# A change to a kernel

A Trainium2 kernel in raw Bass. Each change is traced through the code before it is run; then its result is given, and at the end why.

## The inputs

The reference program's inputs, by name, type and shape:

~~~text
x: float32 [3125, 256]
src: int32 [100000]
dst: int32 [100000]
edge_attr_128: float32 [100000, 128]
edge_weight: float32 [100000]
edge_weight_n2: float32 [100000]
L0_gnn_W1: float32 [256, 256]
L0_gnn_W2: float32 [256, 256]
L1_gnn_Wn: float32 [256, 256]
L1_gnn_bn: float32 [256]
L1_gnn_We: float32 [256, 128]
L1_gnn_be: float32 [256]
L1_gnn_attn: float32 [1, 1, 256]
L2_gnn_gamma: float32 [256]
L2_gnn_beta: float32 [256]
L2_gnn_W_in: float32 [256, 256]
L2_gnn_b_in: float32 [256]
L2_gnn_W_out: float32 [256, 256]
L2_gnn_b_out: float32 [256]
L2_gnn_W_x2i: float32 [512, 512]
L2_gnn_b_x2i: float32 [512]
L2_gnn_W_h2h: float32 [256, 512]
L3_gnn_W_conv: float32 [256, 128]
L3_gnn_b_conv: float32 [128]
L3_gnn_W_lin: float32 [128, 64]
L3_gnn_b_lin: float32 [64]
L3_gnn_W_dec1: float32 [64, 128]
L3_gnn_b_dec1: float32 [128]
L3_gnn_W_dec2: float32 [128, 256]
L3_gnn_b_dec2: float32 [256]
~~~

## The kernel

This version passes the check below. Parts that the changes do not touch are left out, as marked.

~~~python
import concourse.bass as bass
from concourse import mybir
from contextlib import ExitStack
fp32 = mybir.dt.float32
bf16 = mybir.dt.bfloat16
i32 = mybir.dt.int32
fp32r = mybir.dt.float32r
ALU = mybir.AluOpType
ACT = mybir.ActivationFunctionType
AX = mybir.AxisListType
ds = bass.ds
N = 3125
# ... lines 13 to 15 left out
P = 125
NB = N // P
EC = E // P
L = 128
BUCKETS = NB * NB
HALF = NB // 5
G = 2 * HALF
RING = 4
PARTS = 5
W = G // PARTS
S = 128
NU = E // L + NB * HALF + 2 * NB
NG = -(-NU // 2)
NT = NG // RING + 1
NGA = (NT + 2) * RING
NUA = 2 * NGA
# ... lines 32 to 35 left out
SRC, DST, WIN, WOUT, EDGE, PAIRS = range(6)
# ... lines 37 to 50 left out
class Steps:
    def __init__(self, sems, unroll, amount=1, i0=0, head=0):
        self.sems, self.unroll, self.amount, self.i0, self.head = sems, unroll, amount, i0, head
# ... lines 54 to 64 left out
    def sem(self, j):
        return self.sems[j % len(self.sems)]
# ... lines 67 to 71 left out
    def freed(self, eng, i, j):
        eng.wait_ge(self.sem(j), self._count(i, j) * self.amount + self.head)
class Chain:
    def __init__(self, eng, sem, start=0):
        self.eng, self.sem, self.start, self.n = eng, sem, start, 0
# ... lines 77 to 83 left out
class Scope:
    def __init__(self, nc, ctx, tag):
        self.nc, self.ctx, self.tag = nc, ctx, tag
        self.sems = []
        self.regs = {}
    def sb(self, name, shape, dt=fp32):
        return self.ctx.enter_context(self.nc.sbuf_tensor(f"{self.tag}_{name}", shape, dt))
    def ps(self, name, shape, dt=fp32):
        return self.ctx.enter_context(self.nc.psum_tensor(f"{self.tag}_{name}", shape, dt))
    def sem(self, name):
        self.sems.append(self.ctx.enter_context(self.nc.semaphore(f"{self.tag}_{name}")))
        return self.sems[-1]
    def registers(self, eng, name):
        if (eng, name) not in self.regs:
            self.regs[eng, name] = [self.ctx.enter_context(eng.register(f"{self.tag}_{name}{n}")) for n in range(G)]
        return self.regs[eng, name]
    def steps(self, name, slots=2, unroll=5, amount=1, head=0):
        return Steps([self.sem(f"{name}{s}") for s in range(slots)], unroll, amount, head=head)
def clear_semaphores(nc, scope):
    with nc.Block() as block:
        @block.gpsimd
        def _(pool):
            numbers = sorted(sem.num for sem in scope.sems)
            first = [n for n in numbers if n - 1 not in numbers]
            last = [n for n in numbers if n + 1 not in numbers]
            for a, b in zip(first, last):
                pool.sem_clear(range(a, b + 1))
def load_rows(sp, rows, sem):
    for tile, vector in rows:
        sp.dma_start(tile[:, :], vector.partition_broadcast(P)).then_inc(sem, 16)
def group_range(eng, k, d):
    g0 = eng.value_load(k["group_start"][0:1, ds(d, 1)], min_val=0, max_val=NG - 1)
    g1 = eng.value_load(k["group_start"][0:1, ds(d + 1, 1)], min_val=1, max_val=NG)
    return g0, g1
def tiles_of(ps):
    return ps[0:P, 0:NB * TS].rearrange("p (s q) -> p s q", q=TS)
def turns_of(eng, k):
    return eng.value_load(k["group_start"][0:1, 30:31], min_val=1, max_val=NT)
def full_turns_of(eng, k):
    return eng.value_load(k["group_start"][0:1, 29:30], min_val=1, max_val=NT - 1)
def unit_turns_of(eng, k):
    return eng.value_load(k["group_start"][0:1, 28:29], min_val=1, max_val=NT)
class Offsets:
    def __init__(self, eng, s, name, table, most):
        self.eng, self.table, self.most = eng, table, most
        self.regs = s.registers(eng, name)[0:2]
    def load(self, g):
# ... lines 131 to 136 stand in the diff
                         skip_group_check=True)
class Ring:
    def __init__(self, s, parts):
        self.parts = parts
        self.buf = s.sb("ring", [L, RING, len(parts), G * S], bf16)
        self.landed = [s.sem(f"landed{r}") for r in range(RING)]
        self.arrived = s.sem("arrived")
        self.scope = s
    def on_sp(self, sp, k, read):
        hot = k["hot"]
        at = Offsets(sp, self.scope, "unit", k["unit_at"], NUA - 1)
        def load(j):
            for u, unit in enumerate(at.pair()):
                for n, part in enumerate(self.parts):
                    sp.dma_start(self.buf[:, j % RING, n, HALF * S * u:HALF * S * u + HALF * S],
                                 hot[part][ds(unit, 1), :, :].rearrange("o p n -> (o p) n")).then_inc(self.landed[j % RING], 16)
        n = 32 * len(self.parts)
        for j in range(RING - 1):
            at.load(j)
            load(j)
        sp.wait_ge(self.landed[0], n)
        sp.sem_inc(self.arrived, 1)
        with sp.Fori(0, full_turns_of(sp, k)) as i:
            for j in range(RING):
                g = RING * i + j
                sp.wait_ge(self.landed[(j + 1) % RING], n * (i + (j + 1) // RING) + n)
                sp.sem_inc(self.arrived, 1)
                at.load(g + RING - 1)
                for sem in read:
                    sp.wait_ge(sem, g + 1)
                load(j + RING - 1)
        full = full_turns_of(sp, k)
        for j in range(RING):
# ... lines 170 to 173 left out
            if j == 0:
                at.load(g + RING - 1)
                for sem in read:
                    sp.wait_ge(sem, g + 1)
                load(RING - 1)
# ... lines 179 to 185 left out
def phase_count(nc, k, src, dst, w_in, w_out, we, be, attn, A, B, X):
    ctx = ExitStack()
    with ctx:
# ... lines 189 to 219 left out
        stage = f["stage"]
# ... lines 221 to 223 left out
        with nc.Block() as block:
            @block.sync
            def _(sp):
# ... lines 227 to 245 left out
                fills = sp.value_load(k["group_start"][0:1, 31:32], min_val=1, max_val=NCA // w - FILLS)
# ... lines 247 to 251 left out
            def _(pool):
# ... lines 253 to 270 left out
                made(nc.gpsimd.memset(stage[:, :, PAIRS + 2:F], 0.0))
# ... lines 272 to 274 left out
            def _(dve):
# ... lines 276 to 328 left out
                grp, first, starts = f["grp"], f["first"], f["starts"]
# ... lines 330 to 333 left out
                chain(v.tensor_tensor(first[:, :], inc[:, :], most[:, :], ALU.subtract))
                dve.wait_ge(prefixed, 1)
                chain(v.tensor_copy(k["group_start"][0:1, 0:NB + 1], pK[0:1, 128:128 + NB + 1]))
                chain(v.tensor_scalar(turns[:, :], pK[0:1, 128 + NB:129 + NB], (RING + 1) / 2.0, 1.0 / RING, ALU.add, ALU.mult))
                chain(v.tensor_scalar(turns[:, :], turns[:, :], MAGIC, None, ALU.add))
                chain(v.tensor_scalar(k["group_start"][0:1, 30:31], turns[:, :], -MAGIC, None, ALU.add))
                chain(v.tensor_scalar(k["group_start"][0:1, 29:30], turns[:, :], -MAGIC, -1.0, ALU.add, ALU.add))
                chain(v.tensor_scalar(spare[:, 0:1], pK[0:1, 128 + NB:129 + NB], 2.0, FILL // 2 + 2.0 * RING + 2 - FILL * FILLS, ALU.mult, ALU.add))
                chain(v.tensor_scalar(spare[:, 0:1], spare[:, 0:1], 1.0 / FILL, MAGIC, ALU.mult, ALU.add))
                chain(v.tensor_scalar(k["group_start"][0:1, 31:32], spare[:, 0:1], -MAGIC, 1.0, ALU.add, ALU.max))
                chain(v.tensor_scalar(spare[:, 1:2], pK[0:1, 258:259], -3.5, 1.0 / UNROLL, ALU.add, ALU.mult))
                chain(v.tensor_scalar(spare[:, 1:2], spare[:, 1:2], MAGIC, None, ALU.add))
                chain(v.tensor_scalar(k["group_start"][0:1, 28:29], spare[:, 1:2], -MAGIC, 1.0, ALU.add, ALU.add))
# ... lines 347 to 349 left out
                chain(v.tensor_scalar(first[:, :], first[:, :], starts[:, 1:2], None, ALU.add))
                chain(v.tensor_scalar(f["base"][:, :].rearrange("d (f j) -> d f j", f=HALF),
                                      first[:, :].unsqueeze(2).to_broadcast([NB, HALF, HALF]), float(L), -float(L * MID), ALU.mult, ALU.add))
# ... lines 353 to 359 left out
            def _(act):
# ... lines 361 to 363 left out
                for t, field in ((2, DST), (3, SRC), (4, WIN), (5, WOUT)):
                    act.wait_ge(turned, t + 1)
                    s = 8 * (t % 2)
                    if field in (SRC, DST):
                        at = 2 * (PAIRS + field)
                        nc.scalar.copy(stage.bitcast(bf16)[:, :, at:at + 2].rearrange("p (g j) t -> p g j t", j=C),
                                       pT[0:P, s:s + 8, 0:GP].rearrange("p j g -> p g j").unsqueeze(3).to_broadcast([P, GP, C, 2]))
                    nc.scalar.copy(stage[:, :, field].rearrange("p (g j) -> p g j", j=C),
# ... lines 372 to 418 left out
def phase_front(nc, k, edge_attr, A, X, x, w1):
    ctx = ExitStack()
    with ctx:
        b = Scope(nc, ctx, "put")
        f = k["front"]
        stage, dblk, sblk, io25, iop = f["stage"], f["dblk"], f["sblk"], f["io25"], f["iop"]
# ... lines 425 to 448 left out
        acc, begun, starts = (af[0:NB, 1600 + 1000 * q:1600 + 1000 * q + w] for q, w in enumerate((NUA, NUA, NB * HALF + 1)))
# ... lines 450 to 459 left out
        counted, carried, negated, looked = (b.sem(n) for n in ("counted", "carried", "negated", "looked"))
        highs, lows, ranked, staged, added = (b.sem(n) for n in ("highs", "lows", "ranked", "staged", "added"))
# ... lines 462 to 465 left out
        hots, cast, kept, rights, outs, moved, passed = (
            b.sem(n) for n in ("hots", "cast", "kept", "rights", "outs", "moved", "passed"))
# ... lines 468 to 476 left out
        def blocks(eng, step):
            def bound(b):
                return eng.value_load(k["block_start"][0:1, ds(b, 1)], min_val=0, max_val=NU)
            def some(i, n):
                u0, u1 = bound(2 * HALF * i), bound(2 * HALF * i + 1)
                for m in range(n):
                    b = 2 * HALF * i + m
                    last = isinstance(b, int) and b == NB * HALF - 1
                    u0, u1 = u1, step(b, m, i, u0, u1, lambda: None if last else bound(b + 2) if m + 1 < n else None)
# ... lines 486 to 488 left out
        with nc.Block() as block:
# ... lines 490 to 538 left out
            def _(dve):
# ... lines 540 to 555 left out
                def edge_dot(i, u):
                    g, h = 4 * i + u, u % 2
                    dve.wait_ge(loaded[h], 32 * (2 * i + u // 2) + 32)
                    dve.wait_ge(staged, g - 3 + HEAD)
# ... lines 560 to 587 left out
                def turn(chain, i, first, last):
                    for u in range(4):
# ... lines 590 to 593 left out
                        if not (first and u == 0):
                            pick(chain, i - (u == 0), (u - 1) % 4)
                        if u == 1 and not first:
# ... lines 597 to 633 left out
                dve.wait_ge(staged, GP + HEAD)
                chain = Chain(dve, list_chain)
                iou, first = f["iou"], f["first"]
                firstv, bounds = f["firstv"], f["starts"]
                chain(v.tensor_scalar(firstv[:, :], first[:, :], bounds[:, 3:4], None, ALU.add))
# ... lines 639 to 644 left out
                chain(v.tensor_tensor(ended[:, :], ended[:, :], first[:, 0:1], ALU.add))
                chain(v.tensor_scalar(begun, iou[0:NB, :], ended[:, :], None, ALU.is_ge))
                chain(v.scalar_tensor_tensor(begun, iou[0:NB, :], first[:, 0:1], begun, ALU.is_ge, ALU.subtract))
                dve.sem_inc(needed, 1)
                chain(v.tensor_tensor(starts[:, 0:NB * HALF].rearrange("d (e f) -> d e f", f=HALF),
                                      first[:, :].unsqueeze(1).to_broadcast([NB, NB, HALF]),
# ... lines 651 to 677 left out
                with dve.Fori(0, unit_turns_of(dve, k)) as i:
                    for j in range(UNROLL):
# ... lines 680 to 687 left out
                        for t in (SRC, DST):
                            pair = words_in[:, j, :, :].bitcast(bf16)[:, :, 2 * (PAIRS + t):2 * (PAIRS + t) + 2]
                            ins = v.tensor_tensor(hot_of[:, h, t, :, 0:PW].rearrange("l c (n q) -> l c n q", q=2), steps,
                                                  pair.unsqueeze(2).to_broadcast([L, HALF, PW // 2, 2]), ALU.is_equal)
# ... lines 692 to 698 left out
                chain(v.tensor_scalar(ended[:, :], f["starts"][:, 3:4], first[:, 0:1], f["length"][:, :], ALU.add, ALU.add))
                chain(v.tensor_scalar(begun, iou[0:NB, :], ended[:, :], None, ALU.is_ge))
                chain(v.scalar_tensor_tensor(begun, iou[0:NB, :], firstv[:, 0:1], begun, ALU.is_ge, ALU.subtract))
                chain(v.tensor_tensor(ended[:, :], f["starts"][:, 3:4], f["starts"][:, 2:3], ALU.add))
                chain(v.scalar_tensor_tensor(begun, iou[0:NB, :], ended[:, :], begun, ALU.subtract, ALU.mult))
# ... lines 704 to 715 left out
            def _(act):
# ... lines 717 to 721 left out
                def low(i, u):
                    g, h = 4 * i + u, u % 2
                    act.wait_ge(negated, g + 1 + HEAD)
# ... lines 725 to 733 left out
                def put_logit(i, u):
# ... lines 735 to 740 left out
                    nc.scalar.activation(stage[:, ds(g * C, C), EDGE], dot[:, u, :], ACT.Identity, bias=f["becol"][:, :]
                                         ).then_inc(staged, 1)
                def turn(i, first):
                    for u in range(4):
                        high(i, u)
                        if not (first and u < 2):
# ... lines 747 to 749 left out
                        if not (first and u < 1):
                            rank(i - (u < 1), (u - 1) % 4, 0)
                for sem in (highs, lows, ranked, staged, added):
# ... lines 753 to 761 left out
                word_at = b.registers(act, "word_at")[0:1]
                def widen(u):
                    act.load(word_at, f["words_at"][0:1, ds(u, 1)])
# ... lines 765 to 768 left out
                    nc.scalar.copy(k["words"][:, ds(act.snap(word_at[0], min_val=0, max_val=NCW - HALF), HALF), :],
                                   words_in[:, ds(u % UNROLL, 1), :, :].rearrange("p a c (t f) -> p (a c) t f", f=4)[:, :, :, 0]
                                   ).then_inc(kept, 1)
                def evacuate(b, n, i, u1):
                    h, d, q = n % 2, b // HALF if isinstance(b, int) else 2 * i + n // HALF, n % HALF
# ... lines 774 to 777 left out
                    nc.scalar.copy(T[:, h, :, :], ps[:, 2048 * h:2048 * h + KINDS * HALF * TS].rearrange("p (t q) -> p t q", q=TS)[:, :, 0:P]
                                   ).then_inc(moved, 1)
                def store(b, n, i):
                    h, d, q = n % 2, b // HALF if isinstance(b, int) else 2 * i + n // HALF, n % HALF
                    act.wait_ge(moved, b + 1 + 2)
                    act.dma_start(k["counts"][ds(d, 1), :, q * PB * P:(q + 1) * PB * P].rearrange("o p n -> (o p) n"),
                                  T[:, h, 0:HALF, :].rearrange("p s q -> p (s q)")).then_inc(stored[h], 16)
                    act.dma_start(k["pair"][ds(d, 1), :, :, q * PB * P:(q + 1) * PB * P].rearrange("o t p n -> p (o t) n"),
                                  T[:, h, HALF:KINDS * HALF, :].rearrange("p (t s) q -> p t (s q)", t=2)).then_inc(stored[h], 16)
                act.wait_ge(tabled, 1)
                for sem, head in ((stored[0], 32), (stored[1], 32), (cast, SLOT), (moved, 2), (kept, UNROLL - AHEAD)):
                    act.sem_inc(sem, head)
                def step(b, n, i, u0, u1, following):
                    last = isinstance(b, int) and b == NB * HALF - 1
# ... lines 792 to 810 left out
            def _(pe):
# ... lines 812 to 831 left out
                def negate(i, u):
# ... lines 833 to 835 left out
                    t_.matmul(pC[h], minus[:, :], theirs[0:NB, h, :, P:P + NB], start=False, stop=False,
                              skip_group_check=True).then_inc(negated, 1)
# ... lines 838 to 847 left out
                def turn(i, first, last):
                    for u in range(4):
# ... lines 850 to 853 left out
                        if not (first and u == 0):
                            look(i - (u == 0), (u - 1) % 4)
                for sem in (counted, negated, looked):
# ... lines 857 to 870 left out
                for h in range(2):
                    t_.matmul(pN[0:1, h, 0:w], f["last"][:, :], begun[:, h * w:(h + 1) * w], start=True, stop=True).then_inc(rowed, 1)
                for h in range(2):
                    t_.matmul(pW[0:1, h, 0:w], f["starts"][:, 3:4], begun[:, h * w:(h + 1) * w], start=True, stop=True).then_inc(rowed, 1)
# ... lines 875 to 880 left out
                def step(b, n, i, u0, u1, following):
                    h = n % 2
                    tile = (lambda t, c, w=P: ps[:, 2048 * h + TS * (HALF * t + c):2048 * h + TS * (HALF * t + c) + w])
                    pe.wait_ge(moved, b + 1)
# ... lines 885 to 905 left out
                pe.wait_ge(moved, NB * HALF + 2)
                pe.wait_ge(inside, 1)
                for h in range(2):
                    t_.matmul(pU[0:1, h, 0:w], k["ones"][0:NB, 0:1], begun[:, h * w:(h + 1) * w], start=True, stop=True).then_inc(mapped, 1)
# ... lines 910 to 912 left out
            def _(pool):
                for g in range(GP):
                    i, h = g // 2, g % 2
                    pool.wait_ge(placed, 2 * (g // 2) + 2 + HEAD)
                    pool.wait_ge(staged, g + 1 + HEAD)
# ... lines 918 to 920 left out
                    for j in range(C):
                        nc.gpsimd.indirect_dma_start(
                            slots, bass.IndirectOffsetOnAxis(index[:, C * g + j:C * g + j + 1], 0),
                            stage[:, C * g + j, :], None).then_inc(sent[h], 16)
# ... lines 925 to 932 left out
        degree, flag, before = (s.sb(n, [P, NB]) for n in ("degree", "flag", "before"))
# ... lines 934 to 975 left out
def phase_logits(nc, k, logit, negated, scratch):
    ctx = ExitStack()
    with ctx:
# ... lines 979 to 981 left out
        raised, top, tops = s.sb("raised", [L, 2, G * P]), s.sb("top", [L, G // 2 * P]), negated
# ... lines 983 to 1001 left out
        with nc.Block() as block:
            @block.sync
            def _(sp):
# ... lines 1005 to 1008 left out
                def load_hot(g, j):
                    unit_at.load(g)
                    for t, unit in enumerate(unit_at.pair()):
# ... lines 1012 to 1048 left out
            def _(dve):
# ... lines 1050 to 1056 left out
                def total(chain, g, between=lambda: None):
# ... lines 1058 to 1063 left out
                    at = logit[:, ds(G * g, G)]
                    v.scalar_tensor_tensor(at, z[:, :], floor[:, :], at, ALU.subtract, ALU.add).then_inc(ready, 1)
# ... lines 1066 to 1068 left out
                def halve(d, g, first):
                    lift = raised[:, ds(g % 2, 1), :].rearrange("p a n -> p (a n)")
                    dve.wait_ge(lifted, g + 4)
                    dve.wait_ge(joined, d + 1) if first else dve.wait_ge(topped, g + 1)
                    v.tensor_tensor((top if first else pairs)[:, :], lift[:, 0:G // 2 * P], lift[:, G // 2 * P:G * P], ALU.max
                                    ).then_inc(grouped, 1)
                    if first:
# ... lines 1076 to 1081 left out
                chain(v.tensor_reduce(least[0:P, 0:1], k["hs"][:, :], AX.X, ALU.min))
                v.tensor_reduce(least[:, 1:2], k["words"][:, :, 1], AX.X, ALU.min).then_inc(bounded, 1)
                values = k["hs"][:, :]
                chain(v.tensor_copy(v3[:, :, 0], values))
                chain(v.tensor_tensor(rest[:, :], values, v3[:, :, 0], ALU.subtract))
                chain(v.tensor_copy(v3[:, :, 1], rest[:, :]))
                chain(v.tensor_tensor(rest[:, :], rest[:, :], v3[:, :, 1], ALU.subtract))
                v.tensor_copy(v3[:, :, 2], rest[:, :]).then_inc(split, 1)
                dve.wait_ge(gathered, 1)
                chain(v.tensor_reduce(low[:, 0:2], bank(7)[0:1, 0:2 * L].rearrange("p (t l) -> p t l", t=2), AX.X, ALU.min))
                v.tensor_tensor(low[:, 2:3], low[:, 0:1], low[:, 1:2], ALU.add).then_inc(bounded, 1)
                dve.wait_ge(gathered, 2)
                chain(v.tensor_copy(floor[:, :], bank(7)[:, 256:257]))
                for sem, head in ((summed, PZ), (grouped, 2), (joined, 1), (expanded, 2), (topped, 1)):
                    dve.sem_inc(sem, head)
                expand(0)
                expand(1)
                total(chain, 0)
                expand(2)
                dve.wait_ge(ready, 1)
                total(chain, 1)
                n = chain.n
                dve.sem_inc(passed, 1)
                def step(d, g, first):
                    chain = Chain(dve, chain_sem, n + g)
                    halve(d, g, first)
                    expand(g + 3)
# ... lines 1109 to 1116 stand in the diff
                    dve.wait_ge(grouped, g1 + 2)
                    dve.wait_ge(topped, g1 + 1)
                    v.tensor_reduce(tops[:, ds(d, 1), :].rearrange("p a n -> p (a n)"),
                                    top[:, :].rearrange("p (c n) -> p n c", n=P), AX.X, ALU.max).then_inc(joined, 1)
                g0, g1 = group_range(dve, k, NB - 1)
                with dve.Fori(g1, turns_of(dve, k) * RING) as g:
                    dve.wait_ge(looked, g + 4)
                    dve.sem_inc(expanded, 1)
                    dve.wait_ge(looked, g + 5)
                    dve.sem_inc(summed, 1)
                    dve.sem_inc(ready, 1)
                    dve.wait_ge(lifted, g + 4)
                    dve.sem_inc(grouped, 1)
                turns = turns_of(dve, k)
                dve.wait_ge(lifted, turns * RING + 3)
                dve.wait_ge(ready, turns * RING + 2)
                chain = Chain(dve, sloped)
                slope(logit, L)
                dve.wait_ge(turned, 1)
                v.tensor_reduce(greatest[:, :], ps[0:P, 0:NB * L].rearrange("p (b l) -> p b l", l=L), AX.X, ALU.max).then_inc(ended, 1)
                dve.wait_ge(ended, 1)
                slope(greatest[:, :], P)
                for b in range(NB):
                    ins = v.tensor_scalar(diag[:, b, :], k["ident"][0:P, 0:P], greatest[:, b:b + 1], -1.0, ALU.mult, ALU.mult)
                ins.then_inc(ended, 1)
                dve.wait_ge(turned, 2)
                v.tensor_copy(negated, ps[:, 0:NB * L].rearrange("p (b l) -> p b l", l=L)[:, :, 0:P]).then_inc(ended, 1)
                dve.wait_ge(ended, 3)
            @block.scalar
            def _(act):
                for b in range(BLOCKS):
                    act.wait_ge(flipped, b + 1)
                    nc.scalar.copy(rows[:, b, :], bank(b % BANKS)[:, 0:L]).then_inc(copied, 1)
                act.sem_inc(lifted, 3)
# ... lines 1151 to 1164 left out
            def _(pe):
# ... lines 1166 to 1179 left out
                at = Offsets(pe, s, "at", k["block_at"], HALF * (HALF - 1))
                pe.sem_inc(looked, 2)
                def look(g, j):
                    units = at.pair()
                    pe.wait_ge(expanded, g + 3)
                    pe.wait_ge(summed, g + 1)
                    for c in range(G):
                        if c == G // 2:
                            at.load(g + 1)
# ... lines 1189 to 1192 left out
                at.load(0)
# ... lines 1194 to 1210 left out
class Count:
    def __init__(self, scope, name, head=0):
        self.sem, self.head = scope.sem(name), head
# ... lines 1214 to 1217 left out
    def freed(self, eng, d):
        eng.wait_ge(self.sem, d + 1)
# ... lines 1220 to 1226 left out
class RowNorm:
    CHAINED = 5
    def __init__(self, s):
        self.stats, self.mv = s.sb("stats", [P, 2, 6]), s.sb("mv", [P, 2, 2])
        self.ve, self.sd, self.rs = s.sb("ve", [P, 2]), s.sb("sd", [P, 2]), s.sb("rs", [P, 2])
        self.shifted, self.rooted = Count(s, "shifted"), Count(s, "rooted")
        self.passed = s.sem("passed")
# ... lines 1234 to 1302 left out
class Linear:
    KC = D // 128
    def __init__(self, nc, s, k, x, rowed, weights, rows, chained, finish, out):
        self.out = out
        self.nc, self.k, self.x, self.rowed, self.weights, self.chained, self.finish = nc, k, x, rowed, weights, chained, finish
        self.xt = s.sb("xt", [128, 2, self.KC, P])
        self.w = s.sb("w", [128, self.KC, D])
        self.rows = {name: (s.sb(name, [P, vec.shape[-1]]), vec) for name, vec in rows.items()}
        self.tiles = {name: tile for name, (tile, _) in self.rows.items()}
        self.pt, self.po = s.ps("pt", [128, 2, 512]), s.ps("pl", [128, 2, 512])
        self.ready, self.chain_sem = s.sem("ready"), s.sem("lchain")
        self.n_ready = 16 * (1 + len(rows))
        self.turned, self.copied, self.multiplied, self.finished = (
            Count(s, n, 2) for n in ("turned", "copied", "multiplied", "finished"))
    def load(self, sp):
        sp.dma_start(self.w[:, :, :], self.weights.rearrange("(t c) n -> c t n", c=128)).then_inc(self.ready, 16)
        load_rows(sp, self.rows.values(), self.ready)
# ... lines 1320 to 1322 left out
    def pe(self, pe, q, d, h, n):
        t_ = self.nc.tensor
        if q == TURN:
            self.rowed.after(pe, d)
            self.copied.freed(pe, d)
# ... lines 1328 to 1330 left out
        if q == MULTIPLY:
            pe.wait_ge(self.ready, self.n_ready)
            self.copied.after(pe, d)
            self.finished.freed(pe, d)
# ... lines 1335 to 1339 left out
    def act(self, act, d, h, n):
        self.turned.after(act, d)
        self.multiplied.freed(act, d)
# ... lines 1343 to 1353 left out
def phase_conv(nc, k, tag, H, width, chained, make_row, make_tail, following=None):
    ctx = ExitStack()
    with ctx:
# ... lines 1357 to 1379 left out
        def ended(d):
            return JOINT * (PIECES - 1) + d + 1 if isinstance(d, int) and d < JOINT else PIECES * d + PIECES
        with nc.Block() as block:
            @block.sync
            def _(sp):
# ... lines 1385 to 1391 left out
                tail.load(sp)
# ... lines 1393 to 1452 left out
            def _(act):
                def step(d, h, n):
                    if not isinstance(d, int) or d > 0:
# ... lines 1456 to 1468 left out
            def _(dve):
                v = nc.vector
                def step(d, h, n):
                    if not isinstance(d, int) or d > 1:
# ... lines 1473 to 1512 left out
def phase_decode(nc, k, H, X, scratch, a, out):
    ctx = ExitStack()
    with ctx:
# ... lines 1516 to 1547 left out
        with nc.Block() as block:
            @block.sync
            def _(sp):
                def load(i, q):
                    n, group = PIECES * i + q, sets[i]
                    if n >= SLOTS:
                        sp.wait_ge(used, n - SLOTS + 1)
                    sp.dma_start(piece(n, group)[:, :, 0:WIDE], k["counts"][group[0]:group[-1] + 1, :, q * WIDE:(q + 1) * WIDE]
                                 .rearrange("d p n -> p d n")).then_inc(landed[n % SLOTS], 16)
                for i in range(len(sets)):
                    for q in range(PIECES):
                        load(i, q)
# ... lines 1560 to 1707 left out
                        nc.gpsimd.indirect_dma_start(heavy[:, i % 2, m, :], None, count_rows,
                                                     bass.IndirectOffsetOnAxis(k["heavy_at"][:, d:d + 1], 0)).then_inc(fetched[i % 2], 16)
                gather(0)
                gather(1)
                for i, group in enumerate(sets):
                    pool.wait_ge(normed, i + 1)
                    pool.dma_start(out[group[0]:group[-1] + 1].rearrange("d p n -> p d n"), y[:, i % 2, 0:len(group), :]
                                   ).then_inc(stored[i % 2], 16)
                    if i + 2 < len(sets):
                        gather(i + 2)
                pool.wait_ge(stored[0], 16 * 4)
                pool.wait_ge(stored[1], 16 * 3)
        clear_semaphores(nc, s)
def phase_weighted(nc, k, tag, by_dst, H, width, weight, make, attention=None, scratch=None):
    ctx = ExitStack()
    with ctx:
        s = Scope(nc, ctx, tag)
        ring = Ring(s, (SRC, DST))
        lf, rf = (SRC, DST) if by_dst else (DST, SRC)
        left, right = s.sb("left", [L, PARTS, W, P]), s.sb("right", [L, PARTS, W, P])
        T = [scratch[:, :, h * P:h * P + P] for h in range(2)]
        ps = s.ps("ps", [128, 4096])
        moved, last_moved = s.sem("moved"), s.sem("last_moved")
        left_ready, right_ready, used = (s.steps(n, PARTS, PARTS, head=1) for n in ("left", "right", "used"))
        half = 12 if by_dst else 16
        summed, read = (s.sem("summed"), s.sem("read")) if by_dst else (None, None)
# ... lines 1734 to 1746 stand in the diff
            with eng.Fori(0, (NB - 3) // 2) as i:
                for j in range(2):
                    step(2 * i + 3 + j, (j + 1) % 2, 2)
        def tiles_full(eng, g1):
            for f in range(PARTS):
                used.freed(eng, g1, f)
        def tiles_free(eng, d, n):
            if n == 2 and by_dst:
                eng.wait_ge(summed, d - 1)
            elif n == 2:
                for h in range(2):
                    multiplied.freed(eng, d - 1, h)
        with nc.Block() as block:
            @block.sync
            def _(sp):
                ring.on_sp(sp, k, [left_ready.sem(PARTS - 1), rights_read])
            @block.tensor
            def _(pe):
                t_ = nc.tensor
                def multiply(d, h, after_last):
                    if by_dst:
                        pe.wait_ge(moved, 2 * d + 2)
                        if not isinstance(d, int) or d > 0:
                            pe.wait_ge(read, d)
                        for q in range(NB):
                            ins = t_.matmul(product(0), T[h][:, q, :], H[:, q, 0:width], start=(q == 0), stop=(q == NB - 1))
                        ins.then_inc(summed, 1)
                        return
                    pe.wait_ge(moved, 2 * d + 2)
                    for r in range(pairs):
                        if r == 1:
                            pe.wait_ge(last_moved, after_last)
                        if not isinstance(d, int) or d + r // 2 > 0:
                            added.freed(pe, d, r)
# ... lines 1781 to 1784 left out
                def step(d, h, n):
                    g0, g1 = group_range(pe, k, d)
                    if n > 0:
                        pe.wait_ge(moved, 2 * d)
                    if n == 2 and not by_dst:
                        added.freed(pe, d - 1, 1)
                    zero_tiles(nc, k, ps)
                    with pe.Fori(g0, g1) as g:
                        at.load(g)
                        units = at.pair()
                        for f in range(PARTS):
                            left_ready.after(pe, g, f)
                            right_ready.after(pe, g, f)
                            for c in range(W):
                                ins = t_.matmul(tiles_of(ps)[:, ds(units[(W * f + c) // HALF], HALF), :][:, (W * f + c) % HALF, 0:P], left[:, f, c, :], right[:, f, c, :],
                                                start=False, stop=False, skip_group_check=True)
                            ins.then_inc(used.sem(f), 1)
                    if n > 0:
                        multiply(d - 1, 1 - h, d + 1)
                at = Offsets(pe, s, "at", k["block_at"], HALF * (HALF - 1))
                used.begin(pe)
                blocks(pe, step)
                multiply(NB - 1, (NB - 1) % 2, NB)
            @block.scalar
            def _(act):
                def widen(g):
                    r = act.snap(g % RING, min_val=0, max_val=RING - 1)
                    act.wait_ge(ring.arrived, g + 1)
                    for f in range(PARTS):
                        used.freed(act, g, f)
                        nc.scalar.copy(left[:, f, :, :], ring.slot(r, lf, W * f, W * f + W)).then_inc(left_ready.sem(f), 1)
                        if attention:
                            powered.after(act, g, f)
                            nc.scalar.activation(right[:, f, :, :], power[:, f, :, :], ACT.Exp).then_inc(right_ready.sem(f), 1)
# ... lines 1819 to 1826 stand in the diff
                    with act.Fori(g0 + 1, g1) as g:
                        widen(g)
                    tiles_full(act, g1)
                    tiles_free(act, d, n)
                    nc.scalar.copy(T[h][:, 0:half, :], tiles_of(ps)[:, 0:half, 0:P]).then_inc(moved, 1)
                    if n == 2 and by_dst:
                        hooks["act"](act, d - 2)
                left_ready.begin(act)
                if attention:
                    right_ready.begin(act)
                blocks(act, step)
                act.drain().then_inc(left_ready.sem(PARTS - 1), RING)
                if by_dst:
                    for d in (NB - 2, NB - 1):
                        take(d)
                        hooks["act"](act, d)
            @block.vector
            def _(dve):
                v = nc.vector
                def add(d):
                    for r in range(pairs):
                        out = hooks["sum"][:, 2 * r:min(2 * r + 2, NB), :].rearrange("p b n -> p (b n)")
                        multiplied.after(dve, d, r)
                        v.tensor_tensor(out, out, product(r, out.shape[-1]), ALU.add).then_inc(added.sem(r), 1)
                def measure(g):
# ... lines 1852 to 1874 stand in the diff
                        v.tensor_copy(T[h][:, half:NB, :], tiles_of(ps)[:, half:NB, 0:P]).then_inc(moved, 1)
                        if n == 2:
                            hooks["dve"](dve, d - 2)
                        return
                    v.tensor_copy(T[h][:, NB - 1, :], tiles_of(ps)[:, NB - 1, 0:P]).then_inc(last_moved, 1)
                    v.tensor_copy(T[h][:, half:NB - 1, :], tiles_of(ps)[:, half:NB - 1, 0:P]).then_inc(moved, 1)
                    if n > 0:
                        if n == 2:
                            for f in range(2):
                                added.freed(dve, d - 1, f)
                        add(d - 1)
                hooks["start"](dve)
                if attention:
                    powered.begin(dve)
                    dve.sem_inc(measured, 1)
                    measure(0)
                else:
                    right_ready.begin(dve)
                blocks(dve, step)
                dve.drain().then_inc(rights_read, RING)
                if by_dst:
                    for d in (NB - 2, NB - 1):
                        hooks["dve"](dve, d)
                else:
                    for f in range(2):
                        added.freed(dve, NB - 1, f)
                    add(NB - 1)
                    hooks["done"](dve)
            @block.gpsimd
            def _(pool):
                hooks["pool"](pool)
        clear_semaphores(nc, s)
def phase_attended(nc, k, H, X, scratch, attention):
    PER = 9
    def make(s):
        b = {n: s.sb(n, [P, w]) for n, w in (("den", 1), ("stats", 6), ("mv", 2), ("ve", 1), ("sd", 1), ("rs", 1), ("r", D))}
        sums = s.sb("sums", [P, D + 1])
        varied, rooted, chain_sem, passed, finished = (s.sem(n) for n in ("varied", "rooted", "chain", "passed", "finished"))
        def rows(act, d):
            return sums[:, :]
        def act(act, d):
            act.wait_ge(varied, d + 1)
            nc.scalar.activation(b["sd"][:, :], b["ve"][:, :], ACT.Sqrt).then_inc(rooted, 1)
        def dve(dve, d):
            v = nc.vector
            den, stats, mv, ve, sd, rs, r = (b[n][:, :] for n in ("den", "stats", "mv", "ve", "sd", "rs", "r"))
            chain = Chain(dve, chain_sem, d * PER)
            dve.wait_ge(s.read, d + 1)
            chain(v.tensor_scalar(den, sums[:, D:D + 1], 1e-16, None, ALU.add))
            chain(v.reciprocal(den, den))
            chain(v.tensor_scalar(r, sums[:, 0:D], den, 0.0, ALU.mult, ALU.max))
            chain(v.tensor_tensor(r, r, row(X, d), ALU.add))
            chain(v.bn_stats(stats, r))
            dve.sem_inc(passed, 1)
            chain(v.bn_aggr(mv, stats))
            chain(v.tensor_scalar(ve, mv[:, 1:2], EPS, None, ALU.add))
            dve.sem_inc(varied, 1)
            dve.wait_ge(rooted, d + 1)
            chain(v.reciprocal(rs, sd))
            chain(v.tensor_scalar(row(X, d), r, mv[:, 0:1], rs, ALU.subtract, ALU.mult))
            assert chain.n == PER, chain.n
            dve.sem_inc(finished, 1)
# ... lines 1937 to 1946 stand in the diff
def phase_streams(nc, k, X, A, B, a_in, a_out, t, a):
    KC = D // 128
    ctx = ExitStack()
    with ctx:
        s = Scope(nc, ctx, "gio")
        jobs = [(by_dst, out, range(d, min(d + SET, NB))) for by_dst, out in ((True, a_in), (False, a_out)) for d in range(0, NB, SET)]
        WIDE = PB * P
        HELD = 5
        T = s.sb("T", [L, HELD, SET * WIDE])
        mean, scale, root = s.sb("mean", [P, D]), s.sb("scale", [P, D]), s.sb("root", [P, D])
        gm, bt, squares = s.sb("gm", [P, D]), s.sb("bt", [P, D]), s.sb("squares", [P, D])
        vec = s.sb("vec", [128, 6, KC])
        gcol, bcol, scol, rcol = vec[:, 0, :], vec[:, 1, :], vec[:, 4, :], vec[:, 5, :]
        spare = a_out[:, :, :].rearrange("p h n -> p (h n)")
        wdir = spare[:, 0:2 * KC * D].rearrange("p (o t n) -> p o t n", o=2, t=KC)
        wx = spare[:, 1024:1024 + 2 * KC * 2 * D].rearrange("p (t n) -> p t n", n=2 * D)
        wt = spare[:, 3072:3072 + 2 * KC * D].rearrange("p (o t n) -> p o t n", o=2, t=KC)
        vb = spare[:, 4096:4096 + 2 * KC * P].rearrange("p (o t n) -> p o t n", o=2, t=KC)
        rows5 = spare[0:P, 4608:4608 + 2 * HALF * P].rearrange("p (o t n) -> p o t n", o=2, t=HALF)
        part5 = spare[0:P, 5888:5888 + P]
        fifth, same = s.sb("fifth", [P, 1]), s.sb("same", [P, 1])
        pick5, pickq = s.sb("pick5", [P, NB]), s.sb("pickq", [P, HALF])
        po = s.ps("po", [128, 2, 2, 512])
        pm, pt, pw, pu = (s.ps(n, [128, 512]) for n in ("pm", "pt", "pw", "pu"))
        landed = [s.sem(f"landed{f}") for f in range(HELD)]
        used, moved, chain_sem = s.sem("used"), s.sem("moved"), s.sem("chain")
# ... lines 1973 to 1984 left out
        with nc.Block() as block:
            @block.sync
            def _(sp):
                def load(i, q):
                    by_dst, out, group = jobs[i]
                    n = PIECES * i + q
                    if n >= HELD:
                        sp.wait_ge(used, n - HELD + 1)
                    if by_dst:
                        tiles = k["pair"][group[0]:group[-1] + 1, 0, :, q * WIDE:(q + 1) * WIDE]
                    else:
                        tiles = k["pair"][PB * q:PB * q + PB, 1, :, group[0] * P:(group[-1] + 1) * P]
                    sp.dma_start(piece(n, group, by_dst), tiles.rearrange("d p n -> p d n")).then_inc(landed[n % HELD], 16)
                for i in range(len(jobs)):
                    for q in range(PIECES):
                        load(i, q)
            @block.tensor
            def _(pe):
                t_ = nc.tensor
                def stream(i, q):
                    by_dst, out, group = jobs[i]
                    n, w = PIECES * i + q, len(group) * P
                    if i >= 2 and q == 0:
                        pe.wait_ge(moved, 2 * (i - 1))
# ... lines 2009 to 2090 left out
            def _(act):
                def move(i):
                    by_dst, out, group = jobs[i]
                    act.wait_ge(used, PIECES * (i + 1))
                    for h in range(2):
                        nc.scalar.activation(out[:, h, group[0] * P:(group[-1] + 1) * P], po[:, i % 2, h, 0:len(group) * P], ACT.Copy,
                                             scale=scol[:, h:h + 1]).then_inc(moved, 1)
# ... lines 2098 to 2104 left out
                for q in range(HALF):
                    for o in range(2):
                        act.dma_start(rows5[NB * q:NB * q + NB, o, :, :].rearrange("p t n -> p (t n)"),
                                       k["pair"][:, o, ONE, q * WIDE:(q + 1) * WIDE]).then_inc(tallies_in, 16)
# ... lines 2109 to 2177 left out
def phase_attention(nc, k, H, X, scratch):
    with ExitStack() as ctx:
        s = Scope(nc, ctx, "soft")
        logit = k["words"][:, :, 1]
        negated = s.sb("negated", [L, NB, P])
        phase_logits(nc, k, logit, negated[:, :, :], scratch)
        phase_attended(nc, k, H, X, scratch, (logit, negated))
# ... lines 2185 to 2340 left out
def build_program(nc, a, out):
    ctx = ExitStack()
    with ctx:
# ... lines 2344 to 2348 left out
        k = {
# ... lines 2350 to 2352 left out
            "group_start": s.sb("group_start", [1, 32], i32),
# ... lines 2354 to 2364 left out
            "pair": dram("pair", [NB, 2, L, NB * P]), "sent": [s.sem(f"sent{h}") for h in range(2)],
# ... lines 2366 to 2391 left out
        with ExitStack() as sorted_edges:
# ... lines 2393 to 2397 left out
            with ExitStack() as firsts, ExitStack() as fronts:
# ... lines 2399 to 2401 left out
                k["front"] = {"dblk": columns(0), "sblk": columns(1),
                              "stage": B[:, :, :].rearrange("p b (c f) -> p (b c) f", f=F),
                              "iop": k["iop"], "gp1": f.sb("gp1", [128, 1]), "io25": f.sb("io25", [128, NB]),
                              "iou": f.sb("iou", [128, NUA]), "fifth": f.sb("fifth", [P, EC]),
                              "base": f.sb("base", [NB, NB]), "first": f.sb("first", [NB, HALF]), "grp": f.sb("grp", [NB, 1]),
# ... lines 2407 to 2451 left out
~~~

## The check

Each version is built for the chip and then run in the instruction-level simulator with its race detector on. The run must end, and the outputs must be finite and agree with the reference within bounds. A version can fail by a data race, a semaphore race, a deadlock, NaN or inf, wrong values, a read of memory that it has not written, or a refusal by the build. The simulator fills memory that was never written with NaN and refuses most reads of bytes that still belong to an earlier tile.

## Change 1, to the kernel above

~~~diff
--- before.py
+++ after.py
@@ -131,6 +131,15 @@
         self.eng.load(self.regs, self.table[0:1, ds(2 * g, 2)])
     def pair(self):
         return [self.eng.snap(r, min_val=0, max_val=self.most) for r in self.regs]
+class Bounds:
+    def __init__(self, eng, nc, s, k, name):
+        self.eng, self.nc, self.table = eng, nc, k["group_start"]
+        self.regs = s.registers(eng, name)
+    def at(self, d, n=0):
+        regs = self.regs[2 * n:2 * n + 2]
+        self.eng.load(regs, self.table[0:1, ds(d, 2)])
+        first, past = (self.eng.snap(r, donate=True) for r in regs)
+        return self.nc.s_assert_within(first, 0, NG - 1), self.nc.s_assert_within(past, 1, NG)
 def zero_tiles(nc, k, ps, a=0, b=7):
     for q in range(a, b):
         nc.tensor.matmul(ps[:, 512 * q:512 * q + 1], k["zeros_bf"][:, 0:128], k["zeros_bf"][:, 0:1], start=True, stop=False,
@@ -1109,8 +1118,9 @@
                     dve.wait_ge(ready, g + 2)
                     total(chain, g + 2, (lambda: None) if first else (lambda: greater(g)))
                     assert chain.n == 1
+                bounds = Bounds(dve, nc, s, k, "bound")
                 with dve.Fori(0, NB) as d:
-                    g0, g1 = group_range(dve, k, d)
+                    g0, g1 = bounds.at(d)
                     step(d, g0, True)
                     with dve.Fori(g0 + 1, g1) as g:
                         step(d, g, False)
@@ -1734,13 +1744,19 @@
         pairs = -(-NB // 2)
         multiplied, added = (None, None) if by_dst else (s.steps("multiplied", 2, pairs), s.steps("added", 2, pairs))
         product = (lambda h, n=width: ps[0:P, 3584 - 512 * (h % 2):3584 - 512 * (h % 2) + n])
-        s.read = read
+        s.read, s.moved, s.stage = read, moved, None
         hooks = make(s)
         if attention:
             logit, negated = attention
             far, power = s.sb("far", [L, 2, G * S], bf16), s.sb("power", [L, PARTS, W, P])
             measured, powered = s.sem("measured"), s.steps("powered", PARTS, PARTS, head=1)
+            limit, staged, begun = s.sb("limit", [L, 2, P]), s.sem("staged"), s.sem("begun")
         rights_read = measured if attention else right_ready.sem(PARTS - 1)
+        def stage(pool, d):
+            if d >= 2:
+                pool.wait_ge(moved, 2 * d - 2)
+            nc.gpsimd.tensor_copy(limit[:, d % 2, :], negated[:, d, :]).then_inc(staged, 1)
+        s.stage = stage
         def blocks(eng, step):
             for d in range(3):
                 step(d, d % 2, min(d, 2))
@@ -1819,8 +1835,9 @@
                 def take(d):
                     act.wait_ge(summed, d + 1)
                     nc.scalar.copy(hooks["rows"](act, d), product(0)).then_inc(read, 1)
+                bounds = Bounds(act, nc, s, k, "bound")
                 def step(d, h, n):
-                    g0, g1 = group_range(act, k, d)
+                    g0, g1 = bounds.at(d, d if isinstance(d, int) else 3 + h)
                     widen(g0)
                     if n == 2 and by_dst:
                         take(d - 2)
@@ -1852,23 +1869,27 @@
                     dve.wait_ge(ring.arrived, g + 1)
                     v.tensor_scalar(far[:, ds(g % 2, 1), :].rearrange("p a n -> p (a n)"), ring.part(g, rf), -1.0, BIG,
                                     ALU.add, ALU.mult).then_inc(measured, 1)
-                def attend(d, g):
-                    powered.freed(dve, g, PARTS - 1)
-                    measure(g + 1)
+                def attend(h, g):
                     dve.wait_ge(measured, g + 2)
                     for f in range(PARTS):
+                        if f == 2:
+                            powered.freed(dve, g, PARTS - 1)
+                            measure(g + 1)
                         right_ready.freed(dve, g, f)
                         for c in range(W):
                             q = W * f + c
-                            ins = v.scalar_tensor_tensor(power[:, f, c, :], negated[:, ds(d, 1), :].rearrange("p a n -> p (a n)"),
+                            ins = v.scalar_tensor_tensor(power[:, f, c, :], limit[:, h, :],
                                                          logit[:, ds(G * g + q, 1)],
                                                          far[:, ds(g % 2, 1), q * S:q * S + P].rearrange("p a n -> p (a n)"),
                                                          ALU.add, ALU.min)
                         ins.then_inc(powered.sem(f), 1)
+                bounds = Bounds(dve, nc, s, k, "bound")
                 def step(d, h, n):
-                    g0, g1 = group_range(dve, k, d)
+                    g0, g1 = bounds.at(d, d if isinstance(d, int) else 3 + h)
+                    dve.wait_ge(staged, d + 1)
+                    dve.sem_inc(begun, 1)
                     with dve.Fori(g0, g1) as g:
-                        attend(d, g)
+                        attend(h, g)
                     tiles_full(dve, g1)
                     tiles_free(dve, d, n)
                     if by_dst:
@@ -1937,10 +1958,14 @@
         def pool(pool):
             total, totalled = k["total"][:, :], s.sem("totalled")
             nc.gpsimd.memset(total, 0.0).then_inc(totalled, 1)
+            for d in range(4):
+                s.stage(pool, d)
             for d in range(NB):
                 pool.wait_ge(finished, d + 1)
                 pool.wait_ge(totalled, d + 1)
                 nc.gpsimd.tensor_tensor(total, total, X[:, d, :], ALU.add).then_inc(totalled, 1)
+                if d + 4 < NB:
+                    s.stage(pool, d + 4)
             pool.wait_ge(totalled, NB + 1)
         return {"pool": pool, "rows": rows, "act": act, "dve": dve, "start": lambda dve: None}
     phase_weighted(nc, k, "att", True, H, D + 1, None, make, attention, scratch)
~~~

### Trace

**Step 1. The hunks.**
- Hunk 1 adds `Bounds`. It takes `s.registers(eng, name)` (G registers), loads two entries of `group_start`, snaps them with `donate=True` and asserts their ranges.
- Hunk 2, `phase_logits`: the DVE uses `bounds.at(d)` in place of `group_range`.
- Hunk 3, `phase_weighted`: sets `s.moved` and `s.stage`. It adds `limit [L,2,P]`, semaphores `staged` and `begun`, and `stage`, a GpSimd copy of `negated[:, d, :]` into `limit[:, d % 2, :]`.
- Hunk 4: ACT uses `Bounds`, pair `d` or `3 + h`.
- Hunk 5: `attend` reads `limit[:, h, :]`, and `measure(g + 1)` moves to `f == 2`. The DVE `step` uses `Bounds`, waits on `staged` and increments `begun`.
- Hunk 6: the pool calls `stage` for d = 0..3, then `stage(d + 4)` after each total.

**Step 2. Constants.** N = 3125 and P = 125 give NB = 25, HALF = 5, G = 10, PARTS = 5, W = 2. `blocks` runs d = 0, 1, 2 statically with h = d % 2. It then runs 11 trips of d = 2i+3+j with h = (j+1) % 2: d = 3 has h = 1, d = 4 has h = 0, and the last, d = 24, has h = 0. So h = d % 2 throughout, and the reader's slot matches the writer's.

**Step 3. Registers.** The index n takes 0, 1, 2, 4, 3, so the pairs lie in `regs[0:10]`, inside G = 10. Each call site has its own pair. The load reads `group_start[d:d+2]`, at most entry 25, and entries `0:NB + 1` are written in `phase_count`. In `phase_logits` one pair is reloaded at each trip of d, after the waits on `grouped` and `topped` have used g1. What `donate=True` and `s_assert_within` do in the builder, the Trainium skill does not say; nothing here rests on them.

**Step 4. Operand legality.** `limit` and `negated` are both fp32 SBUF tiles of L = 128 partitions starting at partition 0, so the GpSimd copy touches no PSUM. `limit` costs 2·125·4 = 1000 bytes per partition. `scalar_tensor_tensor` has inputs `limit`, `far` and the scalar `logit`, all starting in quadrant 0. `negated` is finished in `phase_logits`, the block before. Only `phase_attended` calls `stage` in the printed code, and it passes `attention`.

**Step 5. First read of `limit`.** The DVE waits `staged ≥ d + 1` before `attend`. `staged` rises only from the pool's copies, each increment attached to its copy, in the order 0, 1, 2, …. Count d + 1 therefore means copy d has completed. The read after write is closed by `dve.wait_ge(staged, d + 1)`.

**Step 6. Can `stage(d)` overwrite the slot while block d − 2 still reads it?** The guard is `pool.wait_ge(moved, 2 * d - 2)`. With `by_dst`, `moved` gets two increments per block: ACT's copy of `T[h][:, 0:half]` and the DVE's copy of `T[h][:, half:NB]`. For d = 2 the wait is `moved ≥ 2`. The count 2 could come from ACT(0) + DVE(0) or from ACT(0) + ACT(1).
- ACT(1) follows `tiles_full(act, g1)` of block 1, which needs the PE's matmuls of block 1.
- Those follow `pe.wait_ge(moved, 2 * d)` = 2 at d = 1. Before that wait only ACT(0) and DVE(0) can have been posted.

So 2 always contains DVE(0). The DVE's copy of block 0 follows `tiles_full(dve, g1)`, which waits on `used` for all parts. That chain runs PE matmul ← `right_ready` ← ACT Exp ← `powered` ← the last `scalar_tensor_tensor` of each part. The reads of `limit[:, 0]` in block 0 are complete by semaphores, not by queue order. For d = 14 the wait is 26, blocks 0..12. For d = 24 it is 46, blocks 0..22. In each case the blocks covered end at d − 2, the last reader of that slot.

**Step 7. Is `moved ≥ 2d − 2` a value the counter holds unambiguously?** It equals the PE's own wait at step d − 1, `2(d − 1)`. Increments of block d − 1 come only after that PE wait has passed, so every even value is a stopping point with a fixed set of contributors. The pool may arrive late and see a larger count, but the set meeting its threshold is the same.

**Step 8. Deadlock through the pool's order.** The pool runs stage 0 and 1 (no wait), stage 2 (`moved ≥ 2`), stage 3 (`moved ≥ 4`), then `finished ≥ 1`, total 0, stage 4, and so on.
- DVE step 0 needs `staged ≥ 1` and step 1 needs 2; both are posted without waits, and they yield `moved` = 4.
- `finished` reaches d + 1 in `hooks["dve"](dve, d)`, run at the end of DVE step d + 2.
- DVE step 2 needs `staged ≥ 3`, available; it posts `finished` = 1. Stage 4 then needs `moved ≥ 6`, posted in step 2 as well.
- In general stage(d+4) needs step d + 2 complete, and step d + 4 is the first to need it.
- The last copy, stage 24, comes at pool d = 20, needing `finished ≥ 21` and `moved ≥ 46`, both from step 22. `staged` ends at 25, the wait of step 24.

Every wait points to an earlier block, so no cycle forms.

**Step 9. Pool neighbours.** `stage(0)` to `stage(3)` follow the memset of `total`, and the copies from stage 4 on follow the add into `total`. They share no bytes with `limit` or `negated`. Successive copies into one slot, d − 2 and d, are separated by `staged` → DVE → `moved` → pool.

**Step 10. The moved `measure`.** `measured` has head 1 and `measure(0)` makes 2. `attend(0)` waits `≥ 2`, which is measure(0). Formerly `measure(g + 1)` was issued before that wait. Now measure(1) is issued after it; the value g + 2 has one source, as before: g = 1 waits 3, which is measure(1).
- measure(g+1) writes `far[(g+1) % 2]`, last read in group g − 1. `powered.freed(dve, g, PARTS - 1)` still stands directly before it, so it waits for the last part of group g − 1.
- Group g reads slot g % 2, a different slot.
- `_count` is left out; the arguments of the call are unchanged.
- measure(g+1) waits `arrived ≥ g + 2`. SP posts that at its trip g, before its wait `measured ≥ g + 1`, and after trip g − 1's wait `measured ≥ g` and `left_ready`, which need nothing from parts 2..4 of group g.
- The total of `measured` increments before the drain is unchanged.

**Step 11. `begun`.** The DVE increments it 25 times by `sem_inc`, and no printed line waits on it. It belongs to scope `s` and is cleared in the later block of `clear_semaphores`, like `passed`. It orders nothing and no access depends on it. `s.moved` is likewise unused in the printed lines.

**Step 12. Weighing.** No step reached a failure on the printed lines. The riskiest new access is the pool's overwrite of `limit[:, d % 2, :]`. It is closed by `pool.wait_ge(moved, 2 * d - 2)`, made exact by `pe.wait_ge(moved, 2 * d)`. The remaining uncertainty lies in the donated registers (ten more on each of ACT and DVE) and in how the detector treats the two-source `moved` wait. The forecast is a pass.

Verdict before the run: it passes the check (chance of passing: 69 in 100).

### Result

The version passed the check. It also gave the right result on a Trainium2 chip.

## Why change 1 passed

A near version read memory that it had not written, or went out of bounds:

~~~text
RuntimeError: Attempt to read data for sbuf tensor all_group_start (id: 14) accessed memory that's partially uninitialized
~~~

From that version to this one (the hunks that bear on the fault; one other is left out):

~~~diff
--- before.py
+++ after.py
@@ -135,9 +135,9 @@
     def __init__(self, eng, nc, s, k, name):
         self.eng, self.nc, self.table = eng, nc, k["group_start"]
-        self.regs = s.registers(eng, name)[0:2]
-    def load(self, d):
-        self.eng.load(self.regs, self.table[0:1, ds(d, 2)])
-    def pair(self):
-        first, past = (self.eng.snap(r) for r in self.regs)
+        self.regs = s.registers(eng, name)
+    def at(self, d, n=0):
+        regs = self.regs[2 * n:2 * n + 2]
+        self.eng.load(regs, self.table[0:1, ds(d, 2)])
+        first, past = (self.eng.snap(r, donate=True) for r in regs)
         return self.nc.s_assert_within(first, 0, NG - 1), self.nc.s_assert_within(past, 1, NG)
 def zero_tiles(nc, k, ps, a=0, b=7):
@@ -1120,7 +1120,6 @@
                     assert chain.n == 1
                 bounds = Bounds(dve, nc, s, k, "bound")
-                bounds.load(0)
                 with dve.Fori(0, NB) as d:
-                    g0, g1 = bounds.pair()
+                    g0, g1 = bounds.at(d)
                     step(d, g0, True)
                     with dve.Fori(g0 + 1, g1) as g:
@@ -1130,5 +1129,4 @@
                     v.tensor_reduce(tops[:, ds(d, 1), :].rearrange("p a n -> p (a n)"),
                                     top[:, :].rearrange("p (c n) -> p n c", n=P), AX.X, ALU.max).then_inc(joined, 1)
-                    bounds.load(d + 1)
                 g0, g1 = group_range(dve, k, NB - 1)
                 with dve.Fori(g1, turns_of(dve, k) * RING) as g:
@@ -1839,7 +1837,6 @@
                     nc.scalar.copy(hooks["rows"](act, d), product(0)).then_inc(read, 1)
                 bounds = Bounds(act, nc, s, k, "bound")
-                bounds.load(0)
                 def step(d, h, n):
-                    g0, g1 = bounds.pair()
+                    g0, g1 = bounds.at(d, d if isinstance(d, int) else 3 + h)
                     widen(g0)
                     if n == 2 and by_dst:
@@ -1850,5 +1847,4 @@
                     tiles_free(act, d, n)
                     nc.scalar.copy(T[h][:, 0:half, :], tiles_of(ps)[:, 0:half, 0:P]).then_inc(moved, 1)
-                    bounds.load(d + 1)
                     if n == 2 and by_dst:
                         hooks["act"](act, d - 2)
@@ -1889,8 +1885,8 @@
                         ins.then_inc(powered.sem(f), 1)
                 bounds = Bounds(dve, nc, s, k, "bound")
-                bounds.load(0)
                 def step(d, h, n):
-                    g0, g1 = bounds.pair()
+                    g0, g1 = bounds.at(d, d if isinstance(d, int) else 3 + h)
                     dve.wait_ge(staged, d + 1)
+                    dve.sem_inc(begun, 1)
                     with dve.Fori(g0, g1) as g:
                         attend(h, g)
@@ -1899,5 +1895,4 @@
                     if by_dst:
                         v.tensor_copy(T[h][:, half:NB, :], tiles_of(ps)[:, half:NB, 0:P]).then_inc(moved, 1)
-                        bounds.load(d + 1)
                         if n == 2:
                             hooks["dve"](dve, d - 2)
~~~

The exposed place was the index into `group_start`, a `[1, 32]` tile. The printed lines of `phase_count` write `0:NB + 1`, which is entries 0 to 25, and then entries 28, 29, 30 and 31. No printed line writes 26 or 27.

`Bounds.at` loads `self.table[0:1, ds(d, 2)]` at the head of block d. Every caller passes d from 0 to 24, so the last load reads entries 24 and 25, both written. These are the entries that `group_range` read.

The near version fetched one block ahead with `bounds.load(d + 1)` at the end of each block, with no guard for the last. At d = 24 that is `ds(25, 2)`: entry 25 is written and entry 26 is not. Both lie inside the tile, which fits "partially uninitialized" on `all_group_start`. The message names no engine. The load is likely the DVE's in `phase_logits`, which runs before `phase_attended`; the ACT and DVE steps of `phase_weighted` held the same load.

The rule comes from the message: a register load of unwritten bytes is refused, whether or not the value is used. No printed line uses that last pair, so harm on a chip looks unlikely (not run).

The other new risk, the overwrite of `limit[:, d % 2, :]`, is held by `pool.wait_ge(moved, 2 * d - 2)`.

The trace in hindsight. Step 3 decided it: "at most entry 25" against the written `0:NB + 1` is the bound that the near version broke.

Step 12 ranked the overwrite of `limit` as riskiest and did not list this index. The result settles its two doubts for this check: the build accepted the donated registers, and the race detector accepted the two-source wait on `moved`.

Step 3's "nothing here rests on them" left `donate=True` and `s_assert_within` unexamined. Steps 6 and 10 rested on the left-out `_count`, `after` and `begin`; only step 10 said so, and only of `_count`.

To carry over. When a change moves or widens a register load from a table of loop bounds, put the last trip's index into the slice and compare every entry read with the entries that were written, not with the tile's size. A load one block ahead needs this check even if its last value is never used.
